# Rework of the layer-0 expert combine on the Vector engine and of the Pool issue order in the layer-1 projection phase

A Trainium2 kernel in raw Bass, reviewed for correctness before it was run.

## The reference

~~~python
import numpy as np
import jax
import jax.numpy as jnp
def _softmax(x, axis=-1):
    return jax.nn.softmax(x, axis=axis)
def _gelu(x):
    return jax.nn.gelu(x, approximate=True)
def _silu(x):
    return jax.nn.silu(x)
def _sigmoid(x):
    return jax.nn.sigmoid(x)
def _layernorm(x, axis=-1, eps=1e-05):
    m = jnp.mean(x, axis=axis, keepdims=True)
    v = jnp.var(x, axis=axis, keepdims=True)
    return (x - m) / jnp.sqrt(v + eps)
def _scatter_add(tgt, idx, src, axis=0):
    return tgt.at[idx].add(src)
def _segment_sum(src, seg, n):
    return jax.ops.segment_sum(src, seg, n)
kernel_name = 'mk_adaln_d2_jaxref_r8_2b1cf7'
def setup_inputs(seed: int=0):
    np.random.seed(seed)
    _w = jnp.asarray
    def _L0_attn_setup():
        import jax, jax.numpy as jnp
        import numpy as np
        NUM_HEADS = 16
        EPS = 1e-06
        def elu_plus_one(x):
            return jax.nn.elu(x) + 1.0
        key = jax.random.key(seed)
        ks = jax.random.split(key, 9)
        B, L, E = (4, 512, 128)
        s = 1.0 / np.sqrt(E)
        return {'query': jax.random.normal(ks[0], (B, L, E), jnp.float32), 'Wq': jax.random.normal(ks[1], (E, E), jnp.float32) * s, 'bq': jax.random.normal(ks[2], (E,), jnp.float32) * 0.01, 'Wk': jax.random.normal(ks[3], (E, E), jnp.float32) * s, 'bk': jax.random.normal(ks[4], (E,), jnp.float32) * 0.01, 'Wv': jax.random.normal(ks[5], (E, E), jnp.float32) * s, 'bv': jax.random.normal(ks[6], (E,), jnp.float32) * 0.01, 'Wo': jax.random.normal(ks[7], (E, E), jnp.float32) * s, 'bo': jax.random.normal(ks[8], (E,), jnp.float32) * 0.01}
    _L0_attn_in = _L0_attn_setup()
    def _L0_ffn_setup():
        import jax, jax.numpy as jnp
        import numpy as np
        H, E, DFF = (128, 8, 512)
        key = jax.random.key(seed)
        ks = jax.random.split(key, 7)
        s = lambda *shape: 1.0 / np.sqrt(shape[-2] if len(shape) > 1 else shape[-1])
        x = jax.random.normal(ks[0], (2, 256, H), dtype=jnp.float32)
        Wr = jax.random.normal(ks[1], (H, E), dtype=jnp.float32) * (1.0 / np.sqrt(H))
        br = jnp.zeros((E,), dtype=jnp.float32)
        W1 = jax.random.normal(ks[2], (E, H, DFF), dtype=jnp.float32) * (1.0 / np.sqrt(H))
        b1 = jnp.zeros((E, DFF), dtype=jnp.float32)
        W2 = jax.random.normal(ks[3], (E, DFF, H), dtype=jnp.float32) * (1.0 / np.sqrt(DFF))
        b2 = jnp.zeros((E, H), dtype=jnp.float32)
        return {'x': x, 'Wr': Wr, 'br': br, 'W1': W1, 'b1': b1, 'W2': W2, 'b2': b2}
    _L0_ffn_in = _L0_ffn_setup()
    _L0_c = _w((lambda *s: np.random.randn(*s).astype(np.float32) * 0.05)(4, 128))
    _L0_wmod = _w((lambda *s: np.random.randn(*s).astype(np.float32) * 0.05)(128, 6 * 128) * 128 ** (-0.5))
    def _L1_attn_setup():
        import jax, jax.numpy as jnp
        import numpy as np
        NUM_HEAD = 16
        D_Q = 64
        D_KV = 64
        ROPE_BASE = 10000.0
        def _cos_sin(seq_len, dim):
            pos = jnp.arange(seq_len, dtype=jnp.float32)[:, None]
            ids = jnp.arange(dim // 2, dtype=jnp.float32)
            theta = ROPE_BASE ** (-2.0 * ids) / (dim // 2)
            r = pos * theta[None, :]
            return (jnp.cos(r), jnp.sin(r))
        def _rope(x, cos, sin):
            b, s, d = x.shape
            xv = x.reshape(b, s, d // 2, 2)
            x0, x1 = (xv[..., 0], xv[..., 1])
            out = jnp.stack([x0 * cos - x1 * sin, x1 * cos + x0 * sin], axis=-1)
            return out.reshape(b, s, d)
        key = jax.random.key(seed)
        ks = jax.random.split(key, 10)
        d_model, d_q, d_kv = (128, D_Q, D_KV)
        b, s = (2, 256)
        w = lambda k, i, o: jax.random.normal(k, (i, o), dtype=jnp.float32) * 0.02
        return {'x': jax.random.normal(ks[0], (b, s, d_model), dtype=jnp.float32), 'Wd_q_w': w(ks[1], d_model, d_q), 'Wd_q_b': jnp.zeros((d_q,), jnp.float32), 'Wu_q_w': w(ks[2], d_q, d_model), 'Wu_q_b': jnp.zeros((d_model,), jnp.float32), 'Wq_r_w': w(ks[3], d_q, d_model), 'Wq_r_b': jnp.zeros((d_model,), jnp.float32), 'Wk_r_w': w(ks[4], d_model, d_model), 'Wk_r_b': jnp.zeros((d_model,), jnp.float32), 'Wd_kv_w': w(ks[5], d_model, d_kv), 'Wd_kv_b': jnp.zeros((d_kv,), jnp.float32), 'Wu_k_w': w(ks[6], d_kv, d_model), 'Wu_k_b': jnp.zeros((d_model,), jnp.float32), 'Wu_v_w': w(ks[7], d_kv, d_model), 'Wu_v_b': jnp.zeros((d_model,), jnp.float32), 'Wo_w': w(ks[8], d_model, d_model), 'Wo_b': jnp.zeros((d_model,), jnp.float32)}
    _L1_attn_in = _L1_attn_setup()
    def _L1_ffn_setup():
        import jax, jax.numpy as jnp
        import numpy as np
        B, S, H = (2, 256, 128)
        N, F, SF, K = (16, 128, 512, 1)
        key = jax.random.key(seed)
        ks = jax.random.split(key, 7)
        std = 0.02
        return {'hidden_states': jax.random.normal(ks[0], (B, S, H), dtype=jnp.float32), 'router_w': jax.random.normal(ks[1], (N, H), dtype=jnp.float32) * std, 'gate_up_proj': jax.random.normal(ks[2], (N, H, 2 * F), dtype=jnp.float32) * std, 'down_proj': jax.random.normal(ks[3], (N, F, H), dtype=jnp.float32) * std, 'shared_gate_w': jax.random.normal(ks[4], (SF, H), dtype=jnp.float32) * std, 'shared_up_w': jax.random.normal(ks[5], (SF, H), dtype=jnp.float32) * std, 'shared_down_w': jax.random.normal(ks[6], (H, SF), dtype=jnp.float32) * std}
    _L1_ffn_in = _L1_ffn_setup()
    _L1_c = _w((lambda *s: np.random.randn(*s).astype(np.float32) * 0.05)(4, 128))
    _L1_wmod = _w((lambda *s: np.random.randn(*s).astype(np.float32) * 0.05)(128, 6 * 128) * 128 ** (-0.5))
    _d = {'L0_attn_query': _L0_attn_in['query'], 'L0_attn_Wq': _L0_attn_in['Wq'], 'L0_attn_bq': _L0_attn_in['bq'], 'L0_attn_Wk': _L0_attn_in['Wk'], 'L0_attn_bk': _L0_attn_in['bk'], 'L0_attn_Wv': _L0_attn_in['Wv'], 'L0_attn_bv': _L0_attn_in['bv'], 'L0_attn_Wo': _L0_attn_in['Wo'], 'L0_attn_bo': _L0_attn_in['bo'], 'L0_ffn_Wr': _L0_ffn_in['Wr'], 'L0_ffn_br': _L0_ffn_in['br'], 'L0_ffn_W1': _L0_ffn_in['W1'], 'L0_ffn_b1': _L0_ffn_in['b1'], 'L0_ffn_W2': _L0_ffn_in['W2'], 'L0_ffn_b2': _L0_ffn_in['b2'], 'L0_c': _L0_c, 'L0_wmod': _L0_wmod, 'L1_attn_Wd_q_w': _L1_attn_in['Wd_q_w'], 'L1_attn_Wd_q_b': _L1_attn_in['Wd_q_b'], 'L1_attn_Wu_q_w': _L1_attn_in['Wu_q_w'], 'L1_attn_Wu_q_b': _L1_attn_in['Wu_q_b'], 'L1_attn_Wq_r_w': _L1_attn_in['Wq_r_w'], 'L1_attn_Wq_r_b': _L1_attn_in['Wq_r_b'], 'L1_attn_Wk_r_w': _L1_attn_in['Wk_r_w'], 'L1_attn_Wk_r_b': _L1_attn_in['Wk_r_b'], 'L1_attn_Wd_kv_w': _L1_attn_in['Wd_kv_w'], 'L1_attn_Wd_kv_b': _L1_attn_in['Wd_kv_b'], 'L1_attn_Wu_k_w': _L1_attn_in['Wu_k_w'], 'L1_attn_Wu_k_b': _L1_attn_in['Wu_k_b'], 'L1_attn_Wu_v_w': _L1_attn_in['Wu_v_w'], 'L1_attn_Wu_v_b': _L1_attn_in['Wu_v_b'], 'L1_attn_Wo_w': _L1_attn_in['Wo_w'], 'L1_attn_Wo_b': _L1_attn_in['Wo_b'], 'L1_ffn_router_w': _L1_ffn_in['router_w'], 'L1_ffn_gate_up_proj': _L1_ffn_in['gate_up_proj'], 'L1_ffn_down_proj': _L1_ffn_in['down_proj'], 'L1_ffn_shared_gate_w': _L1_ffn_in['shared_gate_w'], 'L1_ffn_shared_up_w': _L1_ffn_in['shared_up_w'], 'L1_ffn_shared_down_w': _L1_ffn_in['shared_down_w'], 'L1_c': _L1_c, 'L1_wmod': _L1_wmod}
    _x0 = _d['L0_attn_query']
    _d['L0_attn_query'] = jax.random.normal(jax.random.fold_in(jax.random.key(seed), 1), (4, 1024, 128), dtype=_x0.dtype)
    del _x0
    return _d
def reference(L0_attn_query, L0_attn_Wq, L0_attn_bq, L0_attn_Wk, L0_attn_bk, L0_attn_Wv, L0_attn_bv, L0_attn_Wo, L0_attn_bo, L0_ffn_Wr, L0_ffn_br, L0_ffn_W1, L0_ffn_b1, L0_ffn_W2, L0_ffn_b2, L0_c, L0_wmod, L1_attn_Wd_q_w, L1_attn_Wd_q_b, L1_attn_Wu_q_w, L1_attn_Wu_q_b, L1_attn_Wq_r_w, L1_attn_Wq_r_b, L1_attn_Wk_r_w, L1_attn_Wk_r_b, L1_attn_Wd_kv_w, L1_attn_Wd_kv_b, L1_attn_Wu_k_w, L1_attn_Wu_k_b, L1_attn_Wu_v_w, L1_attn_Wu_v_b, L1_attn_Wo_w, L1_attn_Wo_b, L1_ffn_router_w, L1_ffn_gate_up_proj, L1_ffn_down_proj, L1_ffn_shared_gate_w, L1_ffn_shared_up_w, L1_ffn_shared_down_w, L1_c, L1_wmod):
    def _L0_attn_ref(query, Wq, bq, Wk, bk, Wv, bv, Wo, bo):
        import jax, jax.numpy as jnp
        import numpy as np
        NUM_HEADS = 16
        EPS = 1e-06
        def elu_plus_one(x):
            return jax.nn.elu(x) + 1.0
        B, L, E = query.shape
        H = NUM_HEADS
        d = E // H
        def proj(x, W, b):
            return jnp.einsum('ble,fe->blf', x, W) + b
        def heads(x):
            return x.reshape(B, L, H, d).transpose(0, 2, 1, 3)
        Q = heads(proj(query, Wq, bq))
        K = heads(proj(query, Wk, bk))
        V = heads(proj(query, Wv, bv))
        phiQ = elu_plus_one(Q)
        phiK = elu_plus_one(K)
        S = jnp.einsum('bhki,bhkj->bhij', phiK, V)
        Z = phiK.sum(axis=-2)
        num = jnp.einsum('bhqi,bhij->bhqj', phiQ, S)
        denom = jnp.einsum('bhqi,bhi->bhq', phiQ, Z)[..., None] + EPS
        context = (num / denom).transpose(0, 2, 1, 3).reshape(B, L, E)
        return jnp.einsum('ble,fe->blf', context, Wo) + bo
    def _L0_ffn_ref(x, Wr, br, W1, b1, W2, b2):
        import jax, jax.numpy as jnp
        import numpy as np
        H, E, DFF = (128, 8, 512)
        B, S, Hd = x.shape
        n_exp = W1.shape[0]
        xt = x.reshape(-1, Hd)
        logits = xt @ Wr + br
        probs = jax.nn.softmax(logits, axis=-1)
        gate = jnp.max(probs, axis=-1)
        idx = jnp.argmax(probs, axis=-1)
        h1 = jnp.maximum(jnp.einsum('th,ehf->etf', xt, W1) + b1[:, None, :], 0.0)
        ye = jnp.einsum('etf,efh->eth', h1, W2) + b2[:, None, :]
        onehot = jax.nn.one_hot(idx, n_exp, dtype=xt.dtype)
        y = jnp.einsum('te,eth->th', onehot, ye) * gate[:, None]
        return y.reshape(B, S, Hd)
    def _L1_attn_ref(x, Wd_q_w, Wd_q_b, Wu_q_w, Wu_q_b, Wq_r_w, Wq_r_b, Wk_r_w, Wk_r_b, Wd_kv_w, Wd_kv_b, Wu_k_w, Wu_k_b, Wu_v_w, Wu_v_b, Wo_w, Wo_b):
        import jax, jax.numpy as jnp
        import numpy as np
        NUM_HEAD = 16
        D_Q = 64
        D_KV = 64
        ROPE_BASE = 10000.0
        def _cos_sin(seq_len, dim):
            pos = jnp.arange(seq_len, dtype=jnp.float32)[:, None]
            ids = jnp.arange(dim // 2, dtype=jnp.float32)
            theta = ROPE_BASE ** (-2.0 * ids) / (dim // 2)
            r = pos * theta[None, :]
            return (jnp.cos(r), jnp.sin(r))
        def _rope(x, cos, sin):
            b, s, d = x.shape
            xv = x.reshape(b, s, d // 2, 2)
            x0, x1 = (xv[..., 0], xv[..., 1])
            out = jnp.stack([x0 * cos - x1 * sin, x1 * cos + x0 * sin], axis=-1)
            return out.reshape(b, s, d)
        b, s, d_model = x.shape
        h = NUM_HEAD
        hd = d_model // h
        scale = jnp.sqrt(jnp.float32(h + D_KV + D_Q))
        def heads(t):
            return t.reshape(b, s, h, hd).transpose(0, 2, 1, 3)
        cos, sin = _cos_sin(s, d_model)
        ct_q = x @ Wd_q_w + Wd_q_b
        qt_c = heads(ct_q @ Wu_q_w + Wu_q_b)
        qt_r = heads(_rope(ct_q @ Wq_r_w + Wq_r_b, cos, sin))
        query = qt_c + qt_r
        ct_kv = x @ Wd_kv_w + Wd_kv_b
        kt_c = heads(ct_kv @ Wu_k_w + Wu_k_b)
        kt_r = heads(_rope(x @ Wk_r_w + Wk_r_b, cos, sin))
        key = kt_c + kt_r
        value = heads(ct_kv @ Wu_v_w + Wu_v_b)
        attn = jnp.einsum('bhqd,bhkd->bhqk', query, key) / scale
        attn = jax.nn.softmax(attn, axis=-1)
        out = jnp.einsum('bhqk,bhkd->bhqd', attn, value)
        out = out.transpose(0, 2, 1, 3).reshape(b, s, d_model)
        return out @ Wo_w + Wo_b
    def _L1_ffn_ref(hidden_states, router_w, gate_up_proj, down_proj, shared_gate_w, shared_up_w, shared_down_w):
        import jax, jax.numpy as jnp
        import numpy as np
        B, S, H = (2, 256, 128)
        N, F, SF, K = (16, 128, 512, 1)
        b, s, h = hidden_states.shape
        hidden = hidden_states.reshape(-1, h)
        t = hidden.shape[0]
        logits = hidden @ router_w.T
        top_vals, top_idx = jax.lax.top_k(logits, K)
        scores = jnp.full_like(logits, -jnp.inf)
        scores = scores.at[jnp.arange(t)[:, None], top_idx].set(top_vals)
        scores = jax.nn.sigmoid(scores.astype(jnp.float32)).astype(hidden.dtype)
        routed_in = hidden[None, :, :] * scores.T[:, :, None]
        gate_up = jnp.einsum('nth,nhf->ntf', routed_in, gate_up_proj)
        gate, up = jnp.split(gate_up, 2, axis=-1)
        routed_out = jnp.einsum('ntf,nfh->nth', up * jax.nn.silu(gate), down_proj)
        expert_sum = routed_out.sum(axis=0)
        shared = jax.nn.silu(hidden @ shared_gate_w.T) * (hidden @ shared_up_w.T) @ shared_down_w.T
        return (shared + expert_sum).reshape(b, s, h)
    x = L0_attn_query
    mod = (_silu(L0_c) @ L0_wmod).reshape(L0_c.shape[0], 6, 1, -1)
    sa, ca, ga, sb, cb, gb = (mod[:, 0], mod[:, 1], mod[:, 2], mod[:, 3], mod[:, 4], mod[:, 5])
    ga = (2 * (ga >= 0) - 1) * jnp.maximum(jnp.abs(ga), 0.25)
    gb = (2 * (gb >= 0) - 1) * jnp.maximum(jnp.abs(gb), 0.25)
    h = _layernorm(x, axis=-1) * (1 + ca) + sa
    x = x + ga * _L0_attn_ref(h, L0_attn_Wq, L0_attn_bq, L0_attn_Wk, L0_attn_bk, L0_attn_Wv, L0_attn_bv, L0_attn_Wo, L0_attn_bo)
    h = _layernorm(x, axis=-1) * (1 + cb) + sb
    x = x + gb * _L0_ffn_ref(h, L0_ffn_Wr, L0_ffn_br, L0_ffn_W1, L0_ffn_b1, L0_ffn_W2, L0_ffn_b2)
    mod = (_silu(L1_c) @ L1_wmod).reshape(L1_c.shape[0], 6, 1, -1)
    sa, ca, ga, sb, cb, gb = (mod[:, 0], mod[:, 1], mod[:, 2], mod[:, 3], mod[:, 4], mod[:, 5])
    ga = (2 * (ga >= 0) - 1) * jnp.maximum(jnp.abs(ga), 0.25)
    gb = (2 * (gb >= 0) - 1) * jnp.maximum(jnp.abs(gb), 0.25)
    h = _layernorm(x, axis=-1) * (1 + ca) + sa
    x = x + ga * _L1_attn_ref(h, L1_attn_Wd_q_w, L1_attn_Wd_q_b, L1_attn_Wu_q_w, L1_attn_Wu_q_b, L1_attn_Wq_r_w, L1_attn_Wq_r_b, L1_attn_Wk_r_w, L1_attn_Wk_r_b, L1_attn_Wd_kv_w, L1_attn_Wd_kv_b, L1_attn_Wu_k_w, L1_attn_Wu_k_b, L1_attn_Wu_v_w, L1_attn_Wu_v_b, L1_attn_Wo_w, L1_attn_Wo_b)
    h = _layernorm(x, axis=-1) * (1 + cb) + sb
    x = x + gb * _L1_ffn_ref(h, L1_ffn_router_w, L1_ffn_gate_up_proj, L1_ffn_down_proj, L1_ffn_shared_gate_w, L1_ffn_shared_up_w, L1_ffn_shared_down_w)
    return x
_drawn_inputs = setup_inputs
def setup_inputs(seed=0):
    import zlib
    import numpy as np
    out = dict(_drawn_inputs(seed))
    spreads = {'L0_ffn_br': (0.0, 0.32),
     'L0_ffn_b1': (0.0, 0.8),
     'L0_ffn_b2': (0.0, 0.8),
     'L1_attn_Wd_q_b': (0.0, 0.8),
     'L1_attn_Wu_q_b': (0.0, 0.8),
     'L1_attn_Wq_r_b': (0.0, 0.8),
     'L1_attn_Wk_r_b': (0.0, 0.8),
     'L1_attn_Wd_kv_b': (0.0, 0.8),
     'L1_attn_Wu_k_b': (0.0, 0.8),
     'L1_attn_Wu_v_b': (0.0, 0.8),
     'L1_attn_Wo_b': (0.0, 0.298)}
    factors = {'L0_attn_Wq': 8.0,
     'L0_attn_bq': 8.0,
     'L0_attn_Wk': 7.021,
     'L0_attn_bk': 8.0,
     'L0_attn_Wv': 5.146,
     'L0_attn_bv': 8.0,
     'L0_attn_Wo': 5.082,
     'L0_attn_bo': 8.0,
     'L1_attn_Wd_q_w': 8.0,
     'L1_attn_Wu_q_w': 8.0,
     'L1_attn_Wq_r_w': 8.0,
     'L1_attn_Wk_r_w': 8.0,
     'L1_attn_Wd_kv_w': 8.0,
     'L1_attn_Wu_k_w': 8.0,
     'L1_attn_Wu_v_w': 8.0,
     'L1_attn_Wo_w': 8.0,
     'L1_ffn_router_w': 8.0,
     'L1_ffn_gate_up_proj': 8.0,
     'L1_ffn_down_proj': 8.0,
     'L1_ffn_shared_gate_w': 8.0,
     'L1_ffn_shared_up_w': 8.0,
     'L1_ffn_shared_down_w': 8.0}
    for name, (base, spread) in spreads.items():
        noise = np.random.default_rng([zlib.crc32(name.encode()), seed]).standard_normal(out[name].shape)
        drawn = base * np.exp(spread * noise) if base else spread * noise
        out[name] = jnp.asarray(drawn.astype(out[name].dtype))
    for name, factor in factors.items():
        out[name] = (out[name] * factor).astype(out[name].dtype)
    return out
~~~

## The kernel before

This version passed the check below.

Parts that the change does not touch are left out, as marked.

~~~python
from contextlib import ExitStack
import concourse.bass as bass
import numpy as np
from concourse import mybir
F32, BF16, I32 = mybir.dt.float32, mybir.dt.bfloat16, mybir.dt.int32
ALU = mybir.AluOpType
ACT = mybir.ActivationFunctionType
AX = mybir.AxisListType
P = 128
B, L = 4, 1024
TB = L // P
NT = B * TB
H, HD = 16, 8
E0, F0 = 8, 512
E1, F1 = 16, 128
FS = 512
DR = 64
NS0 = NT + E0
NS1 = NT + E1
FC0 = F0 // P
FCS = FS // P
SA, CA, GA, SB, CB, GB = range(6)
LN_EPS = 1e-5
DEN_EPS = 1e-6
INV_SCALE = 1.0 / 12.0
NPART = 6
KROWS = NPART * HD
MROWS = 3
VW = 32
class Link:
    def __init__(self, eng, sem, base=0):
        self.eng, self.sem, self.base, self.n = eng, sem, base, 0
    def __call__(self, ins):
        self.n += 1
        ins.then_inc(self.sem, 1)
        self.eng.wait_ge(self.sem, self.base + self.n)
LASTING = 5
class Names:
# ... lines 39 to 56 left out
    def sb(self, name, shape, dt=F32):
        return self.ctx.enter_context(self.nc.sbuf_tensor(self.prefix + name, shape, dt))
    def ps(self, name, shape, dt=F32):
        return self.ctx.enter_context(self.nc.psum_tensor(self.prefix + name, shape, dt))
    def sem(self, name):
        self.sems.append(self.nc.alloc_semaphore(self.prefix + name, next(self.numbers)))
# ... lines 63 to 76 left out
def phase_load(nc, D, M):
    with Names(nc, "ld_") as n:
# ... lines 79 to 96 left out
        with nc.Block() as block:
# ... lines 98 to 123 left out
            def _(dve):
                link = Link(dve, dve_step)
                dve.memset(M.zeros[:], 0.0)
                link(dve.memset(M.half[:], -0.5))
# ... lines 128 to 131 left out
                for l in range(2):
                    dve.tensor_copy(scb[l][:], sc[:, l, :].unsqueeze(2).to_broadcast([P, B, P])).then_inc(sc_ready, 1)
                for b in range(B):
                    dve.wait_ge(ld_x[b], 16)
                    for t in range(b * TB, (b + 1) * TB):
                        dve.bn_stats(M.stats[:, t, :], M.x[:, t, :])
                dve.wait_ge(ld_w, 16 * len(w_loads))
                dve.tensor_copy(M.identb[:], M.ident[:])
# ... lines 140 to 142 left out
                dve.wait_ge(mod_out, B)
                cb = M.mod[:, 0, :, CB * P:(CB + 1) * P]
                link(dve.tensor_scalar(cb, cb, 1.0, None, ALU.add))
                bounded_gate(dve, link, M, tmp, 0, GA)
# ... lines 147 to 153 left out
def take_modulation(act, M, l, mod_ps, mod_mm, mod_out):
    for b in range(B):
        act.wait_ge(mod_mm, b + 1)
        act.activation(M.mod[:, l, b, :], mod_ps[b % len(mod_ps)][:, 0:6 * P], ACT.Copy).then_inc(mod_out, 1)
def bounded_gate(dve, link, M, tmp, l, g):
    gv, s, a = M.mod[:, l, :, g * P:(g + 1) * P], tmp[:, 0:B, :], tmp[:, B:2 * B, :]
    link(dve.tensor_scalar(s, gv, 0.0, 2.0, ALU.is_ge, ALU.mult))
    link(dve.tensor_scalar(a, gv, -1.0, None, ALU.mult))
    link(dve.tensor_tensor(a, a, gv, ALU.max))
    link(dve.tensor_scalar(a, a, 0.25, None, ALU.max))
    link(dve.scalar_tensor_tensor(out=gv, in0=s, scalar=-1.0, in1=a, op0=ALU.add, op1=ALU.mult))
def variance_and_mean(dve, link, M, tiles, var_ready):
    st, d, v, mean = M.stats[:, tiles, :], M.ln_d[:, tiles], M.ln_v[:, tiles], M.mean[:, tiles]
    link(dve.tensor_tensor(d, st[:, :, 1], st[:, :, 4], ALU.subtract))
    link(dve.scalar_tensor_tensor(out=v, in0=d, scalar=P / 4.0, in1=d, op0=ALU.mult, op1=ALU.mult))
    link(dve.tensor_tensor(v, v, st[:, :, 2], ALU.add))
    link(dve.tensor_tensor(v, v, st[:, :, 5], ALU.add))
    dve.tensor_scalar(v, v, 1.0 / P, LN_EPS, ALU.mult, ALU.add).then_inc(var_ready, 1)
    link(dve.tensor_tensor(mean, st[:, :, 1], st[:, :, 4], ALU.add))
    link(dve.tensor_scalar(mean, mean, 0.5, None, ALU.mult))
def mean_and_rstd(dve, pool, link, M, var_ready, rstd_ready):
    if dve is not None:
        variance_and_mean(dve, link, M, slice(0, NT), var_ready)
    if pool is not None:
        pool.wait_ge(var_ready, 1)
        for b in range(B):
            tiles = slice(b * TB, (b + 1) * TB)
            pool.tensor_tensor(M.rstd[:, tiles], M.ln_v[:, tiles], M.half[:, tiles], ALU.pow).then_inc(rstd_ready, 1)
def phase_linear_attention(nc, D, M):
    with Names(nc, "la_") as n:
        var_ready, rstd_ready = n.sem("var_ready"), n.sem("rstd_ready")
        dve_ln, dve_step = n.sem("dve_ln"), n.sem("dve_step")
        xn_ready, xn_T, hT_ready = n.sem("xn_ready"), n.sem("xn_T"), n.sem("hT_ready")
# ... lines 187 to 207 left out
        NW = P + H
        TPK = 512 // NW
# ... lines 210 to 212 left out
        NG = len(groups)
        S_AT = NG * 512
        assert S_AT + P + 1 <= 2 * L
        later = [
            (M.tri, D["tri"]), (M.onesm, D["onesm"]), (M.idents, D["idents"].partition_broadcast(P)),
            (M.tiles, D["tiles"].partition_broadcast(P)),
            (M.wr0, D["wr0"]), (M.br0, D["br0"].partition_broadcast(P)),
            (M.w10, D["w10"]), (M.w20, D["w20"]),
# ... lines 221 to 226 left out
        with nc.Block() as block:
            @block.sync
            def _(sp):
                for dst, src in later:
                    sp.dma_start(dst[:], src).then_inc(ld_later, 16)
                for l, ns in enumerate((NS0, NS1)):
                    sp.dma_start(M.sorted[l].rearrange("(s p) e -> p s e", p=P),
                                 M.zeros[:].unsqueeze(1).to_broadcast([P, ns, P])).then_inc(ld_later, 16)
                sp.wait_ge(ld_later, 16 * (2 + len(later)))
            @block.gpsimd
            def _(pool):
                mean_and_rstd(None, pool, None, M, var_ready, rstd_ready)
                def batch(b, first):
                    if not first:
                        pool.wait_ge(o_mm, b * 2)
                        pool.wait_ge(bog_added, b)
                    ga = M.mod[:, 0, b, GA * P:(GA + 1) * P]
                    pool.tensor_tensor(bog[:], M.bo0[:], ga, ALU.mult).then_inc(pool_step, 1)
                    pool.tensor_tensor(wog[:], M.wo0[:], ga, ALU.mult).then_inc(wog_ready, 1)
                    pool.wait_ge(pool_step, b + 1)
                    pool.wait_ge(xn_ready, b * TB + TB)
                    xb = M.x[:, bass.ds(b * TB, TB), :]
                    pool.tensor_tensor(xb, xb, bog[:].unsqueeze(1).to_broadcast([P, TB, P]),
                                       ALU.add).then_inc(bog_added, 1)
                batches(pool, B, batch)
            @block.vector
            def _(dve):
                dve.memset(kvb[:, :, 2 * P:2 * P + 1], 1.0).then_inc(kv_ones, 1)
                mean_and_rstd(dve, None, Link(dve, dve_ln), M, var_ready, rstd_ready)
                def normalise(b):
                    dve.wait_ge(rstd_ready, b + 1)
                    if not (isinstance(b, int) and b == 0):
                        dve.wait_ge(xn_T, b * 2)
                    for t in range(TB):
                        i = b * TB + t
                        dve.tensor_scalar(xn[:, t, :], M.x[:, i, :], M.mean[:, bass.ds(i, 1)],
                                          M.rstd[:, bass.ds(i, 1)], ALU.subtract, ALU.mult).then_inc(xn_ready, 1)
                normalise(0)
                def batch(b, first):
                    link = Link(dve, dve_step, b * (2 * NG + 2))
                    if not first:
                        dve.wait_ge(num_mm, b * NG)
                    for j in range(2):
                        dve.wait_ge(q_mm, b * 2 + j + 1)
                        cols = slice(j * 512, (j + 1) * 512)
                        dve.tensor_scalar(eq[:, cols], psQ[:, cols], M.bq0[:, 0:1], 0.0, ALU.add,
                                          ALU.min).then_inc(q_neg, 1)
                    for j in range(4):
                        dve.wait_ge(kv_mm, b * 4 + j + 1)
                        dve.tensor_tensor(kvb[:, 2 * j:2 * j + 2, 0:2 * P],
                                          psKV[:, j * 512:(j + 1) * 512].rearrange("p (t f) -> p t f", t=2),
                                          M.bkv0[:].unsqueeze(1).to_broadcast([P, 2, 2 * P]),
                                          ALU.add).then_inc(kv_bias, 1)
                        if j % 2 == 1:
                            dve.wait_ge(kv_bias, b * 4 + j + 1)
                            half = slice(4 * (j // 2), 4 * (j // 2) + 4)
                            dve.tensor_scalar(ek[:, half, :], kvb[:, half, 0:P], 0.0, None, ALU.min).then_inc(k_neg, 1)
                    for j in range(2):
                        half = slice(4 * j, 4 * j + 4)
                        dve.wait_ge(k_act, b * 4 + 2 * j + 2)
                        dve.tensor_tensor(phik[:, half, :], ek[:, half, :], phik[:, half, :], ALU.add).then_inc(phik_ready, 1)
# ... lines 288 to 295 left out
                    for g, (t0, t1) in enumerate(groups):
# ... lines 297 to 300 left out
                        dve.tensor_tensor(ctx[:, t0:t1, :].rearrange("p t (h d) -> p t h d", h=H),
                                          nd[:, :, 0:P].rearrange("p t (h d) -> p t h d", h=H),
                                          rden[:, t0:t1, :].unsqueeze(3).to_broadcast([P, t1 - t0, H, HD]),
                                          ALU.mult).then_inc(ctx_ready, 1)
                    dve.wait_ge(bog_added, b + 1)
# ... lines 306 to 310 left out
                    for t in range(TB):
                        dve.bn_stats(M.stats[:, b * TB + t, :], M.x[:, b * TB + t, :])
                ends_apart(dve, batch)
            @block.scalar
            def _(act):
# ... lines 316 to 324 left out
                def batch(b, first):
                    if not first:
                        act.wait_ge(num_mm, b * NG)
                    for j in range(2):
                        cols = slice(j * 512, (j + 1) * 512)
                        act.wait_ge(q_neg, b * 2 + j + 1)
                        act.activation(phiq[:, cols], psQ[:, cols], ACT.Relu, bias=M.bq0[:, 0:1])
                        act.activation(eq[:, cols], eq[:, cols], ACT.Exp).then_inc(q_act, 1)
                    for j in range(2):
                        half = slice(4 * j, 4 * j + 4)
                        act.wait_ge(kv_bias, b * 4 + 2 * j + 2)
                        act.activation(phik[:, half, :], kvb[:, half, 0:P], ACT.Relu).then_inc(k_act, 1)
# ... lines 337 to 346 left out
            def _(pe):
# ... lines 348 to 354 left out
                def batch(b, first):
                    for j in range(2):
                        pe.wait_ge(hT_ready, b * 2 + j + 1)
                        cols = slice(j * 512, (j + 1) * 512)
                        pe.matmul(psQ[:, cols], M.wq0[:], hT[:, cols], start=True, stop=True).then_inc(q_mm, 1)
                    if not first:
# ... lines 361 to 395 left out
SHARED_EARLY = B
class SharedExpert:
# ... lines 398 to 423 left out
    def silu(self, act):
        for k in range(len(self.chunks) * FCS):
# ... lines 426 to 428 left out
            act.activation(self.sg[k % 2][:], self.psG[k % 2][:, 0:512], ACT.Silu).then_inc(self.silu_done, 1)
    def gate(self, dve, i):
        for f in range(FCS):
            k = i * FCS + f
# ... lines 433 to 437 left out
    def finish(self, dve, i):
        M, c = self.M, self.chunks[i]
        dve.wait_ge(self.d_mm, i + 1)
        if i >= 2:
            dve.wait_ge(self.x_added, i - 1)
        gb = M.mod[:, 1, c // 2, GB * P:(GB + 1) * P].unsqueeze(1).to_broadcast([P, 4, P])
        dve.tensor_tensor(self.t[i % 2][:], self.psD[i % 2][:].rearrange("p (t e) -> p t e", t=4), gb, ALU.mult).then_inc(self.scaled, 1)
        dve.wait_ge(self.scaled, i + 1)
# ... lines 446 to 448 left out
def phase_route(nc, D, M, l):
    E, NS, wr = ((E0, NS0, M.wr0), (E1, NS1, M.wr1))[l]
    with Names(nc, f"rt{l}_") as n:
        var_ready, rstd_ready = n.sem("var_ready"), n.sem("rstd_ready")
        dve_ln, dve_step = n.sem("dve_ln"), n.sem("dve_step")
        xn_ready, h_ready, h_T, hT_ready = n.sem("xn_ready"), n.sem("h_ready"), n.sem("h_T"), n.sem("hT_ready")
# ... lines 455 to 474 left out
        def per_tile(v):
            return v.unsqueeze(2).to_broadcast([P, NT, E])
        def per_expert(v, k=NT):
            return v.unsqueeze(1).to_broadcast([v.shape[0], k, E])
        ld_experts = n.sem("ld_experts")
        with nc.Block() as block:
# ... lines 481 to 487 left out
            def _(dve):
                mean_and_rstd(dve, None, Link(dve, dve_ln), M, var_ready, rstd_ready)
                def batch(b, first):
                    dve.wait_ge(rstd_ready, b + 1)
                    link = Link(dve, dve_step, b * (TB + 1))
                    for t in range(TB):
                        i = b * TB + t
                        ins = dve.tensor_scalar(xn[:, t, :], M.x[:, i, :], M.mean[:, bass.ds(i, 1)],
                                                M.rstd[:, bass.ds(i, 1)], ALU.subtract, ALU.mult)
                        ins.then_inc(dve_step, 1)
                        link.n += 1
                    dve.wait_ge(dve_step, link.base + link.n)
                    link(dve.tensor_tensor(xn[:], xn[:], M.mod[:, l, b, CB * P:(CB + 1) * P].unsqueeze(1).to_broadcast([P, TB, P]),
                                           ALU.mult))
                    dve.tensor_tensor(M.h[:, bass.ds(b * TB, TB), :], xn[:],
                                      M.mod[:, l, b, SB * P:(SB + 1) * P].unsqueeze(1).to_broadcast([P, TB, P]),
                                      ALU.add).then_inc(h_ready, 1)
                def batch_all(b, first):
# ... lines 506 to 515 left out
                dve.wait_ge(lg_out, 1)
                link = Link(dve, dve_rt)
                link(dve.tensor_reduce(r1[:], lg[:], AX.X, ALU.max))
                if l == 0:
# ... lines 520 to 523 left out
                    link(dve.reciprocal(posf[:], posf[:]))
                    link(dve.tensor_tensor(M.gate[:], r1[:], posf[:], ALU.mult))
                    link(dve.tensor_tensor(oh[:], t1[:], per_tile(r1[:]), ALU.is_equal))
                else:
                    dve.tensor_scalar(posf[:], r1[:], -1.0, 88.0, ALU.mult, ALU.min).then_inc(shifted, 1)
                    dve.wait_ge(exp_done, 1)
                    link(dve.tensor_scalar(posf[:], posf[:], 1.0, None, ALU.add))
                    link(dve.reciprocal(M.gate[:], posf[:]))
                    link(dve.tensor_tensor(oh[:], lg[:], per_tile(r1[:]), ALU.is_equal))
                link(dve.scalar_tensor_tensor(out=t1[:], in0=oh[:], scalar=-64.0, in1=per_expert(M.idents[:, 0:E]),
# ... lines 534 to 562 left out
                dve.tensor_copy(M.slot[:], posf[:]).then_inc(slot_ready, 1)
                link(dve.tensor_tensor(cmp[:], M.tiles[0:1, 0:NS].unsqueeze(2).to_broadcast([1, NS, E]),
                                       per_expert(ends[0:1, :], NS), ALU.is_ge))
                link(dve.tensor_reduce(cmps[:], cmp[:], AX.X, ALU.add))
                link(dve.tensor_scalar(cmps[:], cmps[:], float(E - 1), None, ALU.min))
                link(dve.tensor_copy(M.expert[:, 0:NS], cmps[:]))
                if l == 0:
                    clear_heads(dve, M)
                    bounded_gate(dve, link, M, tmp, 0, GB)
                    dve.wait_ge(mod_out, B)
                    cb = M.mod[:, 1, :, CB * P:(CB + 1) * P]
                    link(dve.tensor_scalar(cb, cb, 1.0, None, ALU.add))
                    bounded_gate(dve, link, M, tmp, 1, GA)
                    bounded_gate(dve, link, M, tmp, 1, GB)
                if shared:
                    for i in range(SHARED_EARLY + 1):
                        if i < SHARED_EARLY:
                            shared.gate(dve, i)
                        if i >= 1:
                            shared.finish(dve, i - 1)
            @block.gpsimd
            def _(pool):
                mean_and_rstd(None, pool, None, M, var_ready, rstd_ready)
                pool.wait_ge(slot_ready, 1)
                if l == 1:
# ... lines 588 to 626 left out
            def _(act):
# ... lines 628 to 637 left out
                if shared:
                    act.wait_ge(oh_ready, 1)
                    act.wait_ge(h_T, 2 * B)
                    for i in range(NT):
                        act.activation(M.h[:, i, :], M.h[:, i, :], ACT.Copy, scale=M.gate[:, i:i + 1]).then_inc(half_done, 1)
                    shared.silu(act)
class Steps:
    UNROLL = 8
# ... lines 646 to 660 left out
GT = 4
LAG_T, LAG_Y = 3, 4
RING = 4
# ... lines 664 to 697 left out
def phase_experts0(nc, D, M):
    S = Steps(NS0, LAG_Y)
    U = S.UNROLL
# ... lines 701 to 799 left out
QUAD = 4
NGRP = B * H // QUAD
KC = L // P
GSTEPS = 2 * KC
BODY = 2 * GSTEPS
AHEAD = 12
NSTEPS = NGRP * GSTEPS
VC = QUAD * (HD + 1)
STORES = (3, 4)
# ... lines 809 to 827 left out
def phase_project1(nc, D, M):
    with Names(nc, "p1_") as n:
        ld = n.sem("ld_rope")
        var_ready, rstd_ready = n.sem("var_ready"), n.sem("rstd_ready")
        dve_ln, dve_step, dve_add = n.sem("dve_ln"), n.sem("dve_step"), n.sem("dve_add")
        gathered = [n.sem(f"gathered{i}") for i in range(B)]
        weighed = n.sb("weighed", [P, TB, P])
        xn_ready, xn_T, hT_ready = n.sem("xn_ready"), n.sem("xn_T"), n.sem("hT_ready")
        ct_mm, ct_ready, u_mm = n.sem("ct_mm"), n.sem("ct_ready"), n.sem("u_mm")
# ... lines 837 to 848 left out
        vout = n.sb("vout", [P, TB, H, HD + 1])
        psT, psC = n.ps("psT", [P, 512]), n.ps("psC", [P, 512])
        psR = [[n.ps(f"psR{i}_{j}", [P, 512]) for j in range(3)] for i in range(2)]
        RUNS = (((0, 0, 1, 3), (1, 3, 1, 2), (2, 5, 1, 1)),
                ((0, 0, 3, 2), (0, 5, 1, 1), (1, 1, 3, 2), (2, 2, 1, 1)))
        def halves(eng, body):
            def batch(b, first):
                for j in range(2):
                    body(b, j, b * 2 + j, first and j == 0)
            batches(eng, B, batch)
        with nc.Block() as block:
            @block.sync
            def _(sp):
                sp.dma_start(rope[:], D["rope"]).then_inc(ld, 16)
                sp.wait_ge(ones_set, 1)
                for k in M.K:
                    for r in range(2):
                        for p in range(2):
                            sp.dma_start(k[64 * r + KROWS:64 * r + KROWS + MROWS, p, :], ones[0:MROWS, :]).then_inc(ld_ones, 16)
                sp.wait_ge(ld_ones, 16 * 8)
                def batch(b, first):
                    if isinstance(b, int) and b == B - 1:
                        for qk in range(2):
                            sp.wait_ge(qk_stored[qk], 16 * STORES[qk] * b)
                        sp.wait_ge(v_stored, 16 * 4 * b)
                        for a in range(2):
                            load_group(sp, M, a, a)
                    wait_apart(sp, v_out, b * 2 + 3)
                    for q in range(4):
                        sp.dma_start(M.v_rows[bass.ds(b * 4 + q, 1), :, :, :].rearrange("o p t c -> (o p) t c"),
                                     vout[:, :, 4 * q:4 * q + 4, :].rearrange("p t h c -> p t (h c)")).then_inc(v_stored, 16)
                    for qk in range(2):
                        wait_apart(sp, part3, b * 4 + 3 + qk)
                        blocks = M.qk_rows[qk][bass.ds(b * H, H), :, :].rearrange("h (d c) t -> (h d) c t", d=HD)
                        for part, c0, step, count in RUNS[qk]:
                            sp.dma_start(blocks[:, c0:c0 + step * (count - 1) + 1:step, :],
                                         parts[part][:, qk, :].unsqueeze(1).to_broadcast([P, count, L])).then_inc(qk_stored[qk], 16)
                ends_apart(sp, batch)
            @block.gpsimd
            def _(pool):
                def gather(b):
                    for i in range(b * TB, (b + 1) * TB):
                        pool.indirect_dma_start(
                            out=M.h[:, i, :], out_offset=None, in_=M.result[0][:, :],
                            in_offset=bass.IndirectOffsetOnAxis(ap=M.slot[:, i:i + 1], axis=0)).then_inc(gathered[b], 16)
                def rstd(b):
                    pool.wait_ge(var_ready, b + 1)
                    tiles = bass.ds(b * TB, TB)
                    pool.tensor_tensor(M.rstd[:, tiles], M.ln_v[:, tiles], M.half[:, 0:TB], ALU.pow).then_inc(rstd_ready, 1)
                gather(0)
                gather(1)
                rstd(0)
                gather(2)
                def half(b, j, m, first):
                    cols = slice(j * 512, (j + 1) * 512)
                    for qk in range(2):
                        pool.wait_ge(part1, m * 2 + qk + 1)
                        if not first:
                            pool.wait_ge(part3, m * 2 - 1 + qk)
                        pool.tensor_tensor(rest[:, qk, :], full[:, qk, :], parts[0][:, qk, cols],
                                           ALU.subtract).then_inc(rest1, 1)
                        pool.wait_ge(part2, m * 2 + qk + 1)
                        pool.tensor_tensor(parts[2][:, qk, cols], rest[:, qk, :], parts[1][:, qk, cols],
                                           ALU.subtract).then_inc(part3, 1)
                for b in range(B):
                    for j in range(2):
                        half(b, j, b * 2 + j, b == 0 and j == 0)
                        if j == 0 and b < B - 1:
                            rstd(b + 1)
                    if b == 0:
                        gather(3)
            @block.vector
            def _(dve):
                dve.memset(vout[:, :, :, HD:HD + 1], 1.0).then_inc(v_out, 1)
                dve.memset(ones[:], 1.0).then_inc(ones_set, 1)
                dve.wait_ge(ld, 16)
                dve.wait_ge(v_out, 1)
                def combine(b):
                    add = Link(dve, dve_add, b * 3)
                    for t in range(TB):
                        i = b * TB + t
                        if t == 0:
                            dve.wait_ge(gathered[b], 16 * TB)
                        ins = dve.tensor_scalar(weighed[:, t, :], M.h[:, bass.ds(i, 1), :].rearrange("p o e -> p (o e)"),
                                                M.gate[:, bass.ds(i, 1)], None, ALU.mult)
                    add(ins)
                    add(dve.tensor_tensor(weighed[:], weighed[:], M.mod[:, 0, bass.ds(b, 1), GB * P:(GB + 1) * P].to_broadcast([P, TB, P]),
                                          ALU.mult))
                    xb = M.x[:, bass.ds(b * TB, TB), :]
                    add(dve.tensor_tensor(xb, xb, weighed[:], ALU.add))
                    for t in range(TB):
                        i = b * TB + t
                        ins = dve.bn_stats(M.stats[:, bass.ds(i, 1), :].rearrange("p o e -> p (o e)"),
                                           M.x[:, bass.ds(i, 1), :].rearrange("p o e -> p (o e)"))
                    link = Link(dve, dve_ln, b * 7)
                    link(ins)
                    variance_and_mean(dve, link, M, bass.ds(b * TB, TB), var_ready)
                def normalise(m):
                    for t in range(4):
                        i = m * 4 + t
                        dve.tensor_scalar(xn[:, t, :], M.x[:, bass.ds(i, 1), :].rearrange("p o e -> p (o e)"), M.mean[:, bass.ds(i, 1)],
                                          M.rstd[:, bass.ds(i, 1)], ALU.subtract, ALU.mult).then_inc(xn_ready, 1)
                combine(0)
                dve.wait_ge(rstd_ready, 1)
                normalise(0)
                def half(b, j, m, first):
                    link = Link(dve, dve_step, m * 6)
                    dve.wait_ge(v_mm, m + 1)
                    if not first and j == 0:
                        dve.wait_ge(v_stored, b * 64)
                    dve.tensor_tensor(vout[:, 4 * j:4 * j + 4, :, 0:HD], psC[:].rearrange("p (t h d) -> p t h d", t=4, h=H),
                                      M.bv1[:].rearrange("p (h d) -> p h d", h=H).unsqueeze(1).to_broadcast([P, 4, H, HD]),
                                      ALU.add).then_inc(v_out, 1)
                    if not (isinstance(m, int) and m == 2 * B - 1):
                        if j == 1:
                            dve.wait_ge(rstd_ready, b + 2)
                        dve.wait_ge(xn_T, m + 1)
                        normalise(m + 1)
                    for qk in range(2):
                        u, a, s = psR[qk]
                        bu = 1 + 3 * qk
                        ra, rb = ras[qk], rbs[qk]
                        dve.wait_ge(u_mm, m * 2 + qk + 1)
                        dve.scalar_tensor_tensor(out=ra[:], in0=a[:], scalar=M.bcol1[:, bu + 1:bu + 2],
                                                 in1=rope[:, 0, j * 512:(j + 1) * 512], op0=ALU.add, op1=ALU.mult).then_inc(dve_step, 1)
                        link.n += 1
                        link(dve.scalar_tensor_tensor(out=rb[:], in0=s[:], scalar=M.bcol1[:, bu + 2:bu + 3],
                                                      in1=rope[:, 1, j * 512:(j + 1) * 512], op0=ALU.add, op1=ALU.mult))
                        link(dve.tensor_tensor(ra[:], ra[:], rb[:], ALU.add))
                        if not first:
                            dve.wait_ge(rest1, m * 2 - 1 + qk)
                        dve.scalar_tensor_tensor(out=full[:, qk, :], in0=u[:], scalar=M.bcol1[:, bu:bu + 1],
                                                 in1=ra[:], op0=ALU.add, op1=ALU.add).then_inc(full_ready, 1)
                    if j == 0 and b < B - 1:
                        combine(b + 1)
                def batch(b, first):
                    for j in range(2):
                        half(b, j, b * 2 + j, first and j == 0)
                for b in range(B):
                    batch(b, b == 0)
            @block.scalar
            def _(act):
                def project(m, b):
                    if not (isinstance(m, int) and m == 0):
                        act.wait_ge(u_mm, m * 2)
                    wait_apart(act, xn_T, m + 1)
                    act.activation(hT[:], psT[:], ACT.Identity, bias=M.modcol[:, 1, 0, bass.ds(b, 1)],
# ... lines 996 to 999 left out
                def half(b, j, m, first):
                    if not (isinstance(m, int) and m == 2 * B - 1):
                        project(m + 1, b + j)
                    cols = slice(j * 512, (j + 1) * 512)
                    for qk in range(2):
                        act.wait_ge(full_ready, m * 2 + qk + 1)
# ... lines 1006 to 1043 left out
def phase_attention1(nc, D, M):
    with Names(nc, "at_") as n:
# ... lines 1046 to 1081 left out
        with nc.Block() as block:
# ... lines 1083 to 1112 left out
            def _(pe):
                def a_tile(i, s, t):
                    slot, half, tiles = a_step(s)
                    h, qt = tiles[t]
                    q0 = (half * 4 + qt) * P
                    if s % GSTEPS == 0 and t == 0:
# ... lines 1119 to 1176 left out
            def _(dve):
                def a_max_tile(i, s, t):
                    slot, half, tiles = a_step(s)
                    h, qt = tiles[t]
                    dve.wait_ge(a_mm, i * (2 * BODY) + 2 * s + t + 1)
                    if s % KC == 0 and t == 0 and beyond(i, s, KC + 1):
# ... lines 1183 to 1202 left out
            def _(pool):
                def split(i, s):
                    link = Link(pool, pool_step, unit(i, s) * 4)
                    pool.wait_ge(a_max, i * (2 * BODY) + 2 * s + 2)
                    if beyond(i, s, KC):
# ... lines 1208 to 1238 left out
def phase_output1(nc, D, M):
    with Names(nc, "o1_") as n:
# ... lines 1241 to 1250 left out
        with nc.Block() as block:
            @block.gpsimd
            def _(pool):
                ga = M.mod[:, 1, :, GA * P:(GA + 1) * P]
                pool.tensor_tensor(wog[:], M.wo1[:].unsqueeze(1).to_broadcast([P, B, P]), ga, ALU.mult).then_inc(wog_ready, 1)
                pool.tensor_tensor(bog[:], M.bo1[:].unsqueeze(1).to_broadcast([P, B, P]), ga, ALU.mult).then_inc(pool_step, 1)
                pool.wait_ge(pool_step, 1)
                for b in range(B):
                    xb = M.x[:, b * TB:(b + 1) * TB, :]
                    pool.tensor_tensor(xb, xb, bog[:, b, :].unsqueeze(1).to_broadcast([P, TB, P]), ALU.add).then_inc(bog_added, 1)
            @block.tensor
            def _(pe):
# ... lines 1263 to 1293 left out
            def _(dve):
                def add(i):
                    dve.wait_ge(o_mm, i + 1)
                    dve.wait_ge(bog_added, i // TB + 1)
                    dve.tensor_tensor(M.x[:, i, :], M.x[:, i, :], psO[i % 2][:, 0:P], ALU.add).then_inc(added, 1)
                def stats(i):
                    dve.wait_ge(added, i + 1)
                    dve.bn_stats(M.stats[:, i, :], M.x[:, i, :])
                for k in range(NT + 3):
                    if k < NT:
# ... lines 1304 to 1310 left out
                        dve.tensor_tensor(ctx[k % 2][:].rearrange("p (h d) -> p h d", h=H), nd[:, :, 0:HD],
                                          rden[k % 2][:].unsqueeze(2).to_broadcast([P, H, HD]), ALU.mult).then_inc(ctx_ready, 1)
                    if 2 <= k < NT + 2:
                        add(k - 2)
                    if k >= 3:
                        stats(k - 3)
def phase_experts1(nc, D, M):
    S = Steps(NS1, LAG_Y)
    U = S.UNROLL
# ... lines 1320 to 1416 left out
def phase_shared1(nc, D, M):
    NC = 2 * B
    FIRST = SHARED_EARLY
    with Names(nc, "s1_") as n:
        gathered = [n.sem(f"gathered{i}") for i in range(NC)]
        weighed, x_steps, stored = n.sem("weighed"), n.sem("x_steps"), n.sem("stored")
        psG, psU = [n.ps(f"psG{i}", [P, 512]) for i in range(2)], [n.ps(f"psU{i}", [P, 512]) for i in range(2)]
        shared = SharedExpert(n, M, range(FIRST, NC), psG, psU)
# ... lines 1425 to 1432 left out
        with nc.Block() as block:
            @block.gpsimd
            def _(pool):
                for i in range(NT):
                    pool.indirect_dma_start(
                        out=M.h[:, i, :], out_offset=None, in_=M.result[1][:, :],
                        in_offset=bass.IndirectOffsetOnAxis(ap=M.slot[:, i:i + 1], axis=0)).then_inc(gathered[i // 4], 16)
                for g in gathered:
                    pool.wait_ge(g, 64)
            @block.tensor
# ... lines 1443 to 1453 left out
            def _(dve):
                def add_routed(c):
                    dve.wait_ge(gathered[c], 64)
                    if c >= 2:
                        dve.wait_ge(x_steps, c - 1)
                    gb = M.mod[:, 1, c // 2, GB * P:(GB + 1) * P].unsqueeze(1).to_broadcast([P, 4, P])
                    dve.tensor_tensor(routed[c % 2][:], M.h[:, 4 * c:4 * c + 4, :], gb, ALU.mult).then_inc(weighed, 1)
                    dve.wait_ge(weighed, c + 1)
                    if c >= FIRST:
                        if c - FIRST < shared.finished:
# ... lines 1464 to 1466 left out
                for i, (two, late) in enumerate(turns):
                    if i < len(shared.chunks):
                        shared.gate(dve, i)
                    if late is not None:
                        if late < 2 * i:
# ... lines 1472 to 1515 left out
def declare(nc, M):
    M.x = M.sb("x", [P, NT, P])
    M.stats = M.sb("stats", [P, NT, 6])
    M.ln_d, M.ln_v = M.sb("ln_d", [P, NT]), M.sb("ln_v", [P, NT])
    M.mean, M.rstd, M.half = M.sb("mean", [P, NT]), M.sb("rstd", [P, NT]), M.sb("half", [P, NT])
    M.mod = M.sb("mod", [P, 2, B, 6 * P])
    M.modcol = M.sb("modcol", [P, 2, 2, B])
    M.gate, M.zeros = M.sb("gate", [P, NT]), M.sb("zeros", [P, P])
    M.slot, M.expert = M.sb("slot", [P, NT], I32), M.sb("expert", [1, NS1], I32)
    M.sorted = [nc.dram_tensor(f"sorted{l}", [s * P, P], F32).ap() for l, s in enumerate((NS0, NS1))]
    M.result = [nc.dram_tensor(f"result{l}", [s * P, P], F32).ap() for l, s in enumerate((NS0, NS1))]
    M.qk_rows = [nc.dram_tensor(f"{x}_rows", [B * H, KROWS, L], BF16).ap() for x in "qk"]
    M.v_rows = nc.dram_tensor("v_rows", [NGRP, P, KC, VC], F32).ap()
    M.m_rows = nc.dram_tensor("m_rows", [2, MROWS * QUAD * 4, P], BF16).ap()
# ... lines 1530 to 1533 left out
    M.tri, M.onesm = M.sb("tri", [P, P]), M.sb("onesm", [P, P])
    M.idents, M.tiles = M.sb("idents", [P, E1]), M.sb("tiles", [P, NS1])
    M.wr0, M.br0 = M.sb("wr0", [P, E0]), M.sb("br0", [P, E0])
    M.wd1, M.wuq1, M.wukv1, M.wkr1 = (M.sb("wd1", [P, 2 * DR]), M.sb("wuq1", [P, 3 * P]),
# ... lines 1538 to 1556 left out
def layout(a):
# ... lines 1558 to 1560 left out
    return {
# ... lines 1562 to 1570 left out
        "tri": (r[:, None] < r[None, :]).astype(np.float32), "onesm": np.ones((P, P), np.float32),
        "idents": np.arange(E1, dtype=np.float32), "tiles": np.arange(NS1, dtype=np.float32),
        "wr0": a["L0_ffn_Wr"], "br0": a["L0_ffn_br"],
        "w10": a["L0_ffn_W1"].transpose(1, 0, 2),
# ... lines 1575 to 1593 left out
def kernel(**inputs):
# ... lines 1595 to 1598 left out
    for name, a in layout(inputs).items():
        arrays[f"in_{name}"] = np.ascontiguousarray(a)
        D[name] = nc.dram_tensor(f"in_{name}", list(a.shape), F32, kind="ExternalInput").ap()
    out = nc.dram_tensor("out_0", [B, L, P], F32, kind="ExternalOutput").ap()
# ... lines 1603 to 1605 left out
~~~

## The change

The combine step at the head of `phase_project1` weighs each gathered expert row by its gate and by the layer-0 `gb` modulation, adds it to `M.x` and takes the layer-norm statistics. The new version fuses the two multiplications into one `scalar_tensor_tensor` per tile, which drops a full pass over `weighed` and one semaphore step per batch. It indexes with plain integers and slices, since `b` is a Python value here. Pool now computes the first reciprocal standard deviation directly after the first gather, so normalisation need not wait for the issue of the second batch's gathers.

~~~diff
--- before.py
+++ after.py
@@ -895,10 +895,10 @@
                     pool.wait_ge(var_ready, b + 1)
                     tiles = bass.ds(b * TB, TB)
                     pool.tensor_tensor(M.rstd[:, tiles], M.ln_v[:, tiles], M.half[:, 0:TB], ALU.pow).then_inc(rstd_ready, 1)
                 gather(0)
+                rstd(0)
                 gather(1)
-                rstd(0)
                 gather(2)
                 def half(b, j, m, first):
                     cols = slice(j * 512, (j + 1) * 512)
                     for qk in range(2):
@@ -923,27 +923,22 @@
                 dve.memset(ones[:], 1.0).then_inc(ones_set, 1)
                 dve.wait_ge(ld, 16)
                 dve.wait_ge(v_out, 1)
                 def combine(b):
-                    add = Link(dve, dve_add, b * 3)
-                    for t in range(TB):
-                        i = b * TB + t
-                        if t == 0:
-                            dve.wait_ge(gathered[b], 16 * TB)
-                        ins = dve.tensor_scalar(weighed[:, t, :], M.h[:, bass.ds(i, 1), :].rearrange("p o e -> p (o e)"),
-                                                M.gate[:, bass.ds(i, 1)], None, ALU.mult)
+                    add = Link(dve, dve_add, b * 2)
+                    tiles = range(b * TB, (b + 1) * TB)
+                    dve.wait_ge(gathered[b], 16 * TB)
+                    for i in tiles:
+                        ins = dve.scalar_tensor_tensor(out=weighed[:, i % TB, :], in0=M.h[:, i, :], scalar=M.gate[:, i:i + 1],
+                                                       in1=M.mod[:, 0, b, GB * P:(GB + 1) * P], op0=ALU.mult, op1=ALU.mult)
                     add(ins)
-                    add(dve.tensor_tensor(weighed[:], weighed[:], M.mod[:, 0, bass.ds(b, 1), GB * P:(GB + 1) * P].to_broadcast([P, TB, P]),
-                                          ALU.mult))
-                    xb = M.x[:, bass.ds(b * TB, TB), :]
+                    xb = M.x[:, tiles[0]:tiles[-1] + 1, :]
                     add(dve.tensor_tensor(xb, xb, weighed[:], ALU.add))
-                    for t in range(TB):
-                        i = b * TB + t
-                        ins = dve.bn_stats(M.stats[:, bass.ds(i, 1), :].rearrange("p o e -> p (o e)"),
-                                           M.x[:, bass.ds(i, 1), :].rearrange("p o e -> p (o e)"))
+                    for i in tiles:
+                        ins = dve.bn_stats(M.stats[:, i, :], M.x[:, i, :])
                     link = Link(dve, dve_ln, b * 7)
                     link(ins)
-                    variance_and_mean(dve, link, M, bass.ds(b * TB, TB), var_ready)
+                    variance_and_mean(dve, link, M, slice(tiles[0], tiles[-1] + 1), var_ready)
                 def normalise(m):
                     for t in range(4):
                         i = m * 4 + t
                         dve.tensor_scalar(xn[:, t, :], M.x[:, bass.ds(i, 1), :].rearrange("p o e -> p (o e)"), M.mean[:, bass.ds(i, 1)],
~~~

## The check

The check is the build for the chip, then a run in the instruction-level simulator with its race detector on. The run must end, and the outputs must be finite and agree with the reference within bounds. The ways it can end:

A. it passes
B. a data race: two accesses to the same memory (SBUF, PSUM or DRAM) that nothing orders, a PSUM bank conflict among them
C. a semaphore race: a wait that different increments can meet, or an increment or clear that is not ordered with a wait and can change what the wait sees
D. deadlock or hang: instructions wait on each other for ever, whether the build finds the cycle, the simulator stops, or the run times out
E. NaN or inf turns up in an output or on the way
F. wrong values: finite, but they differ from the reference by more than the check allows
G. a read of memory that was never written or still holds another tile's data, or an access out of bounds
H. the build refuses the kernel: no space, an operand or instruction that the hardware rules do not allow, or a check of the builder such as low-precision accumulation
I. the chip stops the program with an error

## The review, before the run

**Pool order (most likely place for a hang).**
- `rstd(0)` now stands before `gather(1)` and waits on `var_ready >= 1`. That increment comes from `combine(0)` through `variance_and_mean`.
- `combine(0)` waits only on `gathered[0] >= 16 * TB = 128`. The eight DMAs of `gather(0)` supply it, and they are issued before the wait.
- Ahead of `combine(0)`, DVE needs `ld` from SP and its own `v_out` memset. Neither depends on Pool, so there is no cycle.
- `combine(1)` runs inside DVE's `half(0, 0)`. `gather(1)` and `gather(2)` are issued before Pool's first `half`, and Pool waits for `var_ready >= 2` only after that.
- `gather(3)` follows Pool's `half(0, 1)` as before. `combine(3)` is called in batch 2, well after it.
- `rstd_ready` still counts 1 to 4 in the same order.

**`dve_add` counts.**
- `Link(dve, dve_add, b * 2)` is called twice per combine: once on the last multiply and once on the addition to `xb`.
- The waits are 1,2 / 3,4 / 5,6 / 7,8 against two increments per trip, so the base matches.
- The old code had three links and base `b * 3`; both numbers were changed together.
- No visible code outside `combine` waits on `dve_add`. Parts of the Scalar and Tensor engine code are not shown. A Scalar or Tensor wait on the old count of 3 per batch would hang, but the visible handshakes use `xn_ready`, `xn_T` and `u_mm`.

**`dve_ln` counts.** One link on the last `bn_stats`, four before the variance result and two for the mean make seven, which agrees with `b * 7`.

**`weighed`.**
- Eight instructions write slots `i % TB` = 0 to 7, each once. Only the last carries an increment.
- The old multiply loop used the same pattern, relying on one engine completing in order, and it passed.
- The reader is `tensor_tensor(xb, xb, weighed[:], ALU.add)`, which follows the wait. That reader is itself linked, so the next combine cannot overwrite `weighed` early.
- The removed in-place multiply by `gb` leaves no orphan dependency.

**`M.h`.** Each gather writes its own tiles. DVE reads them after the full 128 of that batch's own semaphore. Delaying `gather(1)` and `gather(2)` only moves writes to tiles 8–23 later; `combine(0)` reads 0–7. Nothing shown in the phase writes `M.h` otherwise.

**`M.x`, `M.stats`, `M.ln_v`, `M.mean`, `M.rstd`.**
- `bn_stats` follows the linked addition.
- The slice `tiles[0]:tiles[-1] + 1` is `8b:8b + 8`, the same eight tiles as `bass.ds(b * TB, TB)`.
- Pool reads `M.ln_v` after `var_ready`, which sits on the last write of `v`. DVE reads `M.rstd` after `rstd_ready`.
- `combine(b + 1)` touches other columns than the batch being normalised.

**Shapes and build rules.**
- `weighed[:, i % TB, :]`, `M.h[:, i, :]`, `M.stats[:, i, :]` and `M.x[:, i, :]` drop the middle dimension; the first three operands of the product are [128, 128].
- `M.mod[:, 0, b, GB * P:(GB + 1) * P]` is [128, 128], and `M.gate[:, i:i + 1]` is a [128, 1] fp32 pointer scalar.
- `b` is always a Python integer: the calls are `combine(0)` and `combine(b + 1)` under `for b in range(B)`. Integer indexing and `range` are therefore legal.
- Both SBUF inputs start at partition 0, so the quadrant rule in the Trainium skill's VectorE page is met.
- No PSUM operand is involved.

**Numerics.** The new form computes `(h * gate) * gb` in fp32, with the product order of the old two steps. It does not regroup the factors, so the layer-1 router, which is sensitive to small changes, sees essentially unchanged values. `M.gate` and layer 0 of `M.mod` come from earlier phases and were read here before.

**Least trusted place.** The early `rstd(0)`, because Pool now blocks with 16 more gathers unissued. The trace above closes it: nothing up to `var_ready = 1` needs those gathers.

Chances: A 95%, B 1%, C 0.5%, D 1.5%, E 0.3%, F 0.7%, G 0.3%, H 0.6%, I 0.1%.

Forecast: A

## The result

The version passed the check.

## Which parts matter

Each of these was run through the same check:

- the change without its part at lines 899 to 900 (from `gather(1)`) of the kernel before: passed the check
- the change without its part at lines 927 to 945 (from `add = Link(dve, dve_add, b * 3)`) of the kernel before: passed the check

## Why

The change has two parts. One moves Pool's `rstd(0)` ahead of `gather(1)`; the other rewrites the DVE `combine`. The full version passed, and so did each run with one part left out. Neither part leans on the other.

**Pool order.** In Pool's code `rstd(0)` now stands after `gather(0)` and before `gather(1)`. It waits with `pool.wait_ge(var_ready, b + 1)`, that is for 1. The increment comes from `variance_and_mean` inside DVE's `combine(0)`, whose only wait on Pool is `dve.wait_ge(gathered[b], 16 * TB)`, that is 128 on `gathered[0]`. The eight gathers that raise it are already issued.

`combine(1)` stands at the end of DVE's `half(0, 0)`. Pool issues `gather(1)` and `gather(2)` before its own first `half`, so it waits for `var_ready` 2 only after both. The wait for 128 is also the full sum of eight DMAs sharing one semaphore. By the Trainium skill's page "DMA: Bandwidth & Descriptors", only the full count means all data has landed.

Moving `rstd(0)` one place further up would hang. Pool would stand at `rstd(0)`, before `gather(0)` in code order. DVE would stand at the `gathered[0]` wait in `combine(0)`, before the instruction that raises `var_ready`. Pool would wait for DVE, and DVE for gathers that Pool had not issued (not run).

**The step semaphore.** `combine` lost one of its three linked steps, and the base went with it, to `add = Link(dve, dve_add, b * 2)`. The waits are 1, 2, then 3, 4, up to 8, with two increments per call.

Had the base stayed at `b * 3`, the first wait of `combine(1)` would ask for 4 when only three increments had happened, and DVE would stop for ever. The opposite slip, three links with base `b * 2`, would let that wait for 3 pass on the counts of `combine(0)`, before the eight products were known to be complete (neither run). `Link(dve, dve_ln, b * 7)` stays right: one link on the last `bn_stats`, four before the variance, two for the mean.

**`weighed`.** Each product writes slot `i % TB`, so the eight tiles of a batch fill slots 0 to 7 once each. The addition reads all of `weighed` after `add(ins)`. That addition is itself linked, so the next `combine` cannot write a slot still being read. Without the modulo, `combine(1)` would address slots 8 to 15 of a buffer with eight (not run). As in the passing old loop, only the last of the eight products carries an increment.

**Indices.** `combine` is called as `combine(0)` and as `combine(b + 1)` under `for b in range(B)`, so `b` is a Python integer and `range` is legal. `slice(tiles[0], tiles[-1] + 1)` is 8b to 8b + 8, the same tiles as before. The range needs the `+ 1`; without it `xb` would hold seven tiles against the eight of `weighed[:]`, and the variance would miss the last tile of each batch (not run).

**Numbers.** The old code wrote `h * gate` to the F32 tile `weighed` and then multiplied by `gb`. The fused instruction takes `op0=ALU.mult` with the gate, then `op1=ALU.mult` with the modulation, so the factors keep their grouping. The addition to `xb` and the statistics are unchanged.

The evidence does not settle whether old and new results agree bit for bit, only that the outputs stay within bounds. No time was shown, so any gain in speed is open.

## On a chip

A simulator pass leaves open whether the chip agrees where only the last of eight DVE products or `bn_stats` carries an increment; that pattern is in the code before and after, and no chip run is shown. The hang rule for two SBUF inputs in different quadrants, on the Trainium skill's page "VectorE: DVE Perf Modes", does not make the new instruction the first of a hanging pair, since by the code its operands all start at partition 0.

## The review in hindsight

The forecast was right. The deciding step was the trace for the early `rstd(0)`: "nothing up to `var_ready = 1` needs those gathers". It placed each wait against the issue order on both engines. The `dve_add` count, two links against base `b * 2` over four calls, closed the other real risk.

Two sentences are loose. Under shapes, the review lists four views with `M.stats[:, i, :]` among them and then calls "the first three operands of the product" [128, 128]. `M.stats` is declared `[P, NT, 6]`, its view is [128, 6], and it is no operand of the product; the [128, 128] operands are the `weighed`, `M.h` and `M.mod` views. "16 more gathers unissued" counts `gather(1)` and `gather(2)` as standing behind the wait, but `gather(2)` stood behind `rstd(0)` before the change too, so only eight were newly put behind the wait. Neither slip affects the conclusion.

## What to carry to other kernels

When a chain of linked steps gains or loses a step, recompute the base per trip together with the links, and write out the waits for the first two trips. When a blocking wait moves up in one engine's queue, list what now stands behind it and check that nothing on the way to the awaited increment, on any engine, needs any of it. When a loop variable is used as a Python integer, check every call site, and check that slices made from a range include its last element.
